# A change to a kernel

A Trainium2 kernel in raw Bass. Each change is traced through the code before it is run; then its result is given, and at the end why.

## The inputs

The reference program's inputs, by name, type and shape:

~~~text
x: float32 [32, 64, 256]
cond_64: float32 [32, 64]
mask_BxS_bf1: bool [32, 64]
L0_cond_g_norm: float32 [256]
L0_cond_Wq: float32 [256, 1024]
L0_cond_Wkv: float32 [256, 128]
L0_cond_q_scale: float32 [64]
L0_cond_k_scale: float32 [64]
L0_cond_null_attn_bias: float32 [16]
L0_cond_w0: float32 [1, 256]
L0_cond_b0: float32 [256]
L0_cond_g0: float32 [256]
L0_cond_w1: float32 [256, 256]
L0_cond_b1: float32 [256]
L0_cond_g1: float32 [256]
L0_cond_w2: float32 [256, 16]
L0_cond_b2: float32 [16]
L0_cond_Wout: float32 [1024, 256]
L0_cond_g_out: float32 [256]
L0_attn_Wq: float32 [256, 256]
L0_attn_Wk: float32 [256, 256]
L0_attn_Wv: float32 [256, 256]
L0_attn_Wo: float32 [256, 256]
L0_attn_decay_logit: float32 []
L0_attn_out_scale: float32 []
L0_cond2_wt: float32 [8, 256]
L0_cond2_wg: float32 [8, 64]
L0_cond2_w_gate: float32 [8, 256, 128]
L0_cond2_w_up: float32 [8, 256, 128]
L0_cond2_w_down: float32 [8, 128, 256]
L0_cond2_sw_gate: float32 [256, 256]
L0_cond2_sw_up: float32 [256, 256]
L0_cond2_sw_down: float32 [256, 256]
L0_ffn_W1: float32 [256, 1024]
L0_ffn_b1: float32 [1024]
L0_ffn_W2: float32 [1024, 256]
L0_ffn_b2: float32 [256]
~~~

## The kernel

This version passes the check below. Parts that the changes do not touch are left out, as marked.

~~~python
import concourse.bass as bass
from concourse import mybir
from contextlib import ExitStack
F32 = mybir.dt.float32
F32R = mybir.dt.float32r
U32 = mybir.dt.uint32
I32 = mybir.dt.int32
U8 = mybir.dt.uint8
ALU = mybir.AluOpType
ACT = mybir.ActivationFunctionType
AX_X = mybir.AxisListType.X
P = 128
B, S, D = (32, 64, 256)
T = B * S
NT = T // P
KD = D // P
H, DH = (16, 64)
HP = H // 2
NK = S + 1
QKV = H * DH + 2 * DH
# ... lines 21 to 27 left out
INTER = 1024
FB = INTER // P
G = 4
GT = T // G
TG = GT // P
SB = GT // S
BATCHES = ((0, 8), (8, 8))
NB = len(BATCHES)
CAP = T
SLOTS = 2 * T // P + E
# ... lines 38 to 41 left out
BIG = 1.5e+38
# ... lines 43 to 45 left out
def adaln_attention_ffn(nc, a, out):
    ctx = ExitStack()
    with ctx:
        def sb(name, shape, dt=F32, scope=ctx):
            return scope.enter_context(nc.sbuf_tensor(name, shape, dt))
        xs = sb('xs', [P, NT, D])
# ... lines 52 to 59 left out
        strict = sb('strict', [P, P], F32R)
# ... lines 61 to 77 left out
        first_row = sb('first_row', [P, SLOTS])
        token_id = sb('token_id', [P, NT])
        b2 = sb('b2', [P, D])
        carrier = sb('carrier', [P, 1])
        with ExitStack() as early:
            raw_w1 = sb('raw_w1', [P, KD, D], scope=early)
            raw_qkv = sb('raw_qkv', [P, KD, QKV], scope=early)
            raw_out = sb('raw_out', [P, HP, D], scope=early)
# ... lines 86 to 88 left out
        with ExitStack() as first:
            def s1(name, shape, dt=F32):
                return sb(name, shape, dt, first)
            wqkv_h = s1('wqkv_h', [P, KD, QKV], F32R)
            wqkv_l = s1('wqkv_l', [P, KD, QKV], F32R)
            stage = s1('stage', [P, 3 * D])
            wout_h = s1('wout_h', [P, HP, D], F32R)
            wout_l = s1('wout_l', [P, HP, D], F32R)
            mqk = s1('mqk', [P, KD, D])
# ... lines 98 to 106 stand in the diff
            st6 = s1('st6', [P, 2, 6])
            mv = s1('mv', [P, 2, 2])
            ve1 = s1('ve1', [P, 1])
# ... lines 110 to 121 left out
            sq = s1('sq', [P, H + 1, DH])
            ss = s1('ss', [P, H + 1])
            sc = s1('sc', [P, H + 1])
            rn = s1('rn', [P, H + 1])
            qn = s1('qn', [P, H, DH])
            kn2 = s1('kn2', [P, 2, DH])
            qT = s1('qT', [P, HP, P])
            kh = s1('kh', [P, 2, NK])
            v_same = s1('v_same', [P, 2, DH])
            v_cross = s1('v_cross', [P, 2, DH])
            sim = s1('sim', [P, H, NK])
            mx = s1('mx', [P, H])
            pe = s1('pe', [P, H, NK])
            den = s1('den', [P, H])
            rden = s1('rden', [P, H])
            pr = s1('pr', [P, H * S])
            zn = s1('zn', [P, 2, D])
            znT = s1('znT', [P, KD, P])
            uT = s1('uT', [P, KD, P])
            at = s1('at', [P, P])
            rT_h = s1('rT_h', [P, KD, P], F32R)
            rT_l = s1('rT_l', [P, KD, P], F32R)
            with ExitStack() as early2:
# ... lines 145 to 150 left out
                w2p = s2('w2p', [P, KD, H])
                relT = s2('relT', [H, 2 * DH])
                goutr = s2('goutr', [P, D])
                nulls = s2('nulls', [P, 2 * DH + H])
                nkB, nullb, nv_in = nulls[:, 0:DH], nulls[:, DH:DH + H], nulls[:, DH + H:2 * DH + H]
                nksq = s2('nksq', [P, DH])
                mask_u = s2('mask_u', [P, NT, S], U8)
# ... lines 158 to 203 left out
        w2_l = sb('w2_l', [P, FB, D], F32R)
# ... lines 205 to 215 left out
            lgT = sb('lgT', [E, 2, GT], scope=turned_logits)
        xq = sb('xq', [P, XQ, 2, D])
        yb = sb('yb', [P, 2, 2, D])
# ... lines 219 to 225 stand in the diff
                    v_rawqkv v_lower v_fold   v_decay  v_lin
                    a_sil a_qkvh a_wouth a_raw a_decay   a_tables
                    t_hT t_mlp t_fold    unit_h unit
                    mv1 ln1_ve ln1_rs ln1_nb xn xnT xnT_h xnT_l qkv sq ss ss_c rn qn kn2 v
                    kT_t kh sc7 qT_t qT sim_t biasm sim mx simc pe den rden pr
                    pT_t pT av_t oT_h oT_l wo_t mv2 ln2_ve ln2_rs ln2_nb zn
                    znT_t znT uT_t uT sc_t at rt_t rT_h rT_l vo_t x1
                    f_h f_l xb x1T_t x1T_h x1T_l f2_c cg lg_t lgT_t lgT lgs ra
                    ohs rank_t tab st_x1 one_hot inv_t ld_xq0 ld_xq1 ld_xq2 ld_xq3 st_y0 st_y1 ld_g0 ld_g1 ld_g2 ld_g3
                    bx_t bxh bxl bgu_t bg ba bh bht_t bhh bhl bdn_t by
                    gate_t up_t gs lk hw hh hl down_t p ym yv yT_t yT_h yT_l f1_t fr fh fl f2_t obuf'''.split():
            sems[n] = ctx.enter_context(nc.semaphore('s_' + n))
        counted = {}
        def upto(name):
            counted[name] = counted.get(name, 0) + 1
            return counted[name]
        def due(count):
            return max(count, 0) if isinstance(count, int) else count
# ... lines 244 to 262 left out
        def at_step(mapping, i):
            if isinstance(i, int) and i in mapping:
                mapping[i]()
        def pipeline(e, body, after={}):
# ... lines 267 to 288 left out
        def at_tile(t3, i):
            if isinstance(i, int):
                return t3[:, i, :]
            return t3[:, bass.ds(i, 1), :].rearrange('p o d -> p (o d)')
# ... lines 293 to 300 left out
        def y_buffer(s):
            return xq[:, 0, 0:tiles_of(s), :] if s == PAIRS2 - 1 else yb[:, s % 2, 0:tiles_of(s), :]
        def shared_bank(g, c):
# ... lines 304 to 310 stand in the diff
        def gathered(f, t):
            return 32 * sum(t < n for t0, n in ROUNDS[0:f + 1])
        def shared_of(f, t):
            return 2 * ((ROUNDS[f][0] + t) // TG + 1)
# ... lines 315 to 318 left out
        def _(e):
# ... lines 320 to 322 left out
            def row(name, n):
                return a[name].rearrange('(o d) -> o d', o=1).to_broadcast([n, a[name].shape[0]])
            e.dma_start(xs[:, 0:2, :], x_v[:, 0:2, :]).then_inc(sems['ld_x0'], 16)
            e.dma_start(colsc[:, 0:B2C + 1], a['cols']).then_inc(sems['ld_cols'], 16)
            e.dma_start(nulls[:, :], a['nulls'].to_broadcast([P, 2 * DH + H])).then_inc(sems['ld_cols'], 16)
            e.dma_start(raw_qkv[:, :, H * DH:QKV], kp('c_Wkv')).then_inc(sems['ld_qkv'], 16)
            e.dma_start(raw_qkv[:, :, 2 * QB:H * DH], kp('c_Wq')[:, :, 2 * QB:H * DH]).then_inc(sems['ld_qkv'], 16)
            e.dma_start(raw_qkv[:, :, 0:2 * QB], kp('c_Wq')[:, :, 0:2 * QB]).then_inc(sems['ld_q2'], 16)
            e.dma_start(mask_u[:, :, :].rearrange('p t s -> p (t s)'), a['maskp']).then_inc(sems['ld_mask'], 16)
            for n, name in enumerate(('t_Wq', 't_Wk', 't_Wv', 't_Wo')):
                e.dma_start(raw_att[:, n, :, :], kp(name)).then_inc(sems['ld_att'], 16)
            e.dma_start(goutr[:, :], row('c_g_out', P)).then_inc(sems['ld_att'], 16)
            e.dma_start(xs[:, 2:4, :], x_v[:, 2:4, :]).then_inc(sems['ld_x1'], 16)
            for j in range(2):
# ... lines 337 to 348 stand in the diff
            e.dma_start(late[:, :], a['late']).then_inc(sems['ld_late'], 16)
            e.dma_start(b2[:, :], row('f_b2', P)).then_inc(sems['ld_late'], 16)
            gate_s = a['m_sg'].rearrange('(k p) (u m) -> p k u m', p=P, m=M)
            up_s = a['m_su'].rearrange('(k p) (u m) -> p k u m', p=P, m=M)
# ... lines 353 to 356 left out
            def load_unit(gv, uv, dv, x):
                for n, v in enumerate((gv, uv)):
                    e.dma_start(stage[:, n * D:(n + 1) * D].rearrange('p (k e m) -> p k e m', k=KD, e=1), v[:, :, x, :]).then_inc(sems['ld_u'], 16)
                e.dma_start(stage[:, 2 * D:3 * D].rearrange('p (e n) -> p e n', e=1), dv[:, x, :]).then_inc(sems['ld_u'], 16)
            for u in range(NS):
                e.wait_ge(sems['unit'], due(u))
                load_unit(gate_s, up_s, down_s, bass.ds(u, 1))
            with e.Fori(0, E) as x:
                e.wait_ge(sems['unit'], due(x + NS))
                load_unit(gate_e, up_e, down_e, bass.ds(x, 1))
            x1_v = xdram.ap().rearrange('(t p) d -> p t d', p=P)
            for g in range(G):
                e.wait_ge(sems['x1'], due(TG * (g + 1)))
                e.dma_start(x1_v[:, g * TG:(g + 1) * TG, :], xs[:, g * TG:(g + 1) * TG, :]).then_inc(sems['st_x1'], 16)
# ... lines 371 to 375 left out
            for c in range(KD):
                e.dma_start(fstage[:, c, :], kp('f_W1')[:, c, :]).then_inc(sems['ld_f'], 16)
            for s in range(PAIRS2):
                store_slots(s)
                if 5 <= s < 9:
                    c, part = divmod(s - 5, 2)
                    e.wait_ge(sems['f_l'], due(c + 1))
                    e.dma_start(fstage[:, c, part * BANK:(part + 1) * BANK].rearrange('p (k n) -> p k n', n=D), kp('f_W2')[:, 2 * (s - 5):2 * (s - 5) + 2, :]).then_inc(sems['ld_f'], 16)
            for f in range(NR):
                for c, (t0, n) in enumerate(chunks(f)):
                    i = ROUNDS[f][0] + t0
                    e.wait_ge(sems['obuf'], due(2 * f + c + 1))
                    e.dma_start(out_v[:, i:i + n, :], p_all[:, i:i + n, :]).then_inc(sems['st_out'], 16)
            e.wait_ge(sems['st_out'], 16 * 2 * NR)
        @block.gpsimd
        def _(e):
            def diagonal(t, pattern, base, cm):
                return e.affine_select(out=t, in_=t, compare_op=ALU.not_equal, fill=1.0, base=base, pattern=pattern, channel_multiplier=cm)
            e.memset(half[:, :], -0.5).then_inc(sems['pc'], 1)
            e.wait_ge(sems['pc'], upto('pc'))
            for n, v in enumerate((EPS, -1.0)):
                e.memset(fixed[:, n:n + 1], v)
            e.memset(posrow[:, :], 1.0).then_inc(sems['pc'], 1)
            e.wait_ge(sems['pc'], upto('pc'))
            e.iota(posrow[0:1, 0:DH], pattern=[[-1, DH]], base=S - 1, channel_multiplier=0, allow_small_or_imprecise_dtypes=True).then_inc(sems['pc'], 1)
            e.wait_ge(sems['pc'], upto('pc'))
            e.memset(ident[:, :], 0.0).then_inc(sems['pc'], 1)
            e.wait_ge(sems['pc'], upto('pc'))
            diagonal(ident[:, :], [[-1, P]], 0, 1).then_inc(sems['pc'], 1)
            e.wait_ge(sems['pc'], upto('pc'))
            def position_norm(n):
                e.wait_ge(sems['v_ln'], due(n + 1))
# ... lines 408 to 414 stand in the diff
                e.wait_ge(sems['pc'], upto('pc'))
                e.affine_select(out=before, in_=before, compare_op=ALU.is_gt, fill=0.0, base=0, pattern=[[S, 2], [1, S]], channel_multiplier=-1).then_inc(sems['pc'], 1)
                e.wait_ge(sems['pc'], upto('pc'))
                e.tensor_copy(strict[:, :].rearrange('p (a b) -> p a b', b=S), before).then_inc(sems['pc'], 1)
# ... lines 419 to 427 stand in the diff
                e.memset(cg[:, :, :, :], 0.0).then_inc(sems['pc'], 1)
                e.wait_ge(sems['pc'], upto('pc'))
                e.memset(pair_of[:, :], 0.0).then_inc(sems['pc'], 1)
                e.wait_ge(sems['pc'], upto('pc'))
                diagonal(pair_of[:, :].rearrange('p (a b) -> p a b', b=S), [[-1, 2], [0, S]], 0, 1).then_inc(sems['pc'], 1)
                e.wait_ge(sems['pc'], upto('pc'))
                e.iota(iota_j[:, :], pattern=[[1, SLOTS]], base=0, channel_multiplier=0, allow_small_or_imprecise_dtypes=True).then_inc(sems['pc'], 1)
                e.wait_ge(sems['pc'], upto('pc'))
                for n in range(WORD):
                    e.memset(powers[:, :].rearrange('p (w n) -> p w n', n=WORD)[:, :, n:n + 1], float(E ** n)).then_inc(sems['pc'], 1)
                    e.wait_ge(sems['pc'], upto('pc'))
                for b in range(NB):
                    e.memset(rmask[b][:, :, :], 1.0).then_inc(sems['pc'], 1)
                    e.wait_ge(sems['pc'], upto('pc'))
                    e.memset(rmask[b][:, :, 0:1], 0.0).then_inc(sems['pc'], 1)
                    e.wait_ge(sems['pc'], upto('pc'))
                e.memset(at[:, :], 0.0).then_inc(sems['pc'], 1)
                e.wait_ge(sems['pc'], upto('pc'))
                e.iota(decay[:, :], pattern=[[-1, P]], base=-1, channel_multiplier=1, allow_small_or_imprecise_dtypes=True).then_inc(sems['pc'], 1)
                e.wait_ge(sems['pc'], upto('pc'))
                e.iota(iota_e[:, :], pattern=[[1, E]], base=0, channel_multiplier=0, allow_small_or_imprecise_dtypes=True).then_inc(sems['p_const'], 1)
                e.wait_ge(sems['p_const'], upto('p_const'))
            def after_norm0():
# ... lines 451 to 453 left out
                e.tensor_tensor(col(NRN), col(NSS), half[:, 0:1], ALU.pow).then_inc(sems['p_tables'], 1)
                e.wait_ge(sems['p_tables'], upto('p_tables'))
                late_constants()
            def after_first_projection():
                e.wait_ge(sems['rn'], NB3)
                e.wait_ge(sems['ln1_nb'], 2)
# ... lines 460 to 466 stand in the diff
                mask_bias(0)
            after_keys = {0: first_bias}
            def after_first_scores():
                e.wait_ge(sems['t_fold'], 3)
                e.wait_ge(sems['a_wouth'], 1)
                e.wait_ge(sems['t_mlp'], 3)
                e.wait_ge(sems['v_rawqkv'], due(NB3))
            def mask_decay():
                e.wait_ge(sems['a_decay'], 3)
                e.affine_select(out=decay[:, :], in_=decay[:, :], compare_op=ALU.is_gt, fill=0.0, base=0, pattern=[[-1, P]], channel_multiplier=1).then_inc(sems['p_tables'], 1)
                e.wait_ge(sems['p_tables'], upto('p_tables'))
            def after_second_scores():
# ... lines 479 to 485 stand in the diff
            position_norm(0)
            def body(i, par, live, part):
                if live(0):
                    e.wait_ge(sems['rn'], due(NB3 * (i + 1)))
                    e.wait_ge(sems['ln1_nb'], due(i + 2 if live(1) else NT))
                    if not (isinstance(i, int) and i == 0):
                        e.wait_ge(sems['biasm'], due(i + 1))
                    e.wait_ge(sems['pr'], due(i - 1))
                at_step(after_keys, i)
                if live(-1):
                    e.wait_ge(sems['rden'], due(i))
                    e.wait_ge(sems['pT_t'], due(2 * (i - 1)))
                    e.tensor_tensor(pr[:, :].rearrange('p (h k) -> p h k', h=H), pe[:, :, 0:S], rden[:, :].rearrange('p (h o) -> p h o', o=1).to_broadcast([P, H, S]), ALU.mult).then_inc(sems['pr'], 1)
                if live(-2):
                    e.wait_ge(sems['mv2'], due(2 * (i - 1)))
                    e.tensor_tensor(nm2[:, :], mv[:, 1, 0:1], fixed[:, 1:2], ALU.mult)
                    e.tensor_tensor(ve2[:, :], mv[:, 1, 1:2], fixed[:, 0:1], ALU.add).then_inc(sems['ln2_ve'], 1)
# ... lines 503 to 506 left out
                    e.tensor_tensor(nb2[:, :], nm2[:, :], rs2[:, :], ALU.mult).then_inc(sems['ln2_nb'], 1)
                if part is not None and part[1] == 1:
                    split_unit(part[0])
                if live(0):
                    e.wait_ge(sems['mx'], due(i + 1))
                    e.tensor_tensor(sim[:, :, :], sim[:, :, :], mx[:, :].rearrange('p (h o) -> p h o', o=1).to_broadcast([P, H, NK]), ALU.subtract).then_inc(sems['simc'], 1)
# ... lines 513 to 517 left out
                if live(2):
                    e.wait_ge(sems['mv1'], due(2 * (i + 3)))
                    e.tensor_tensor(nm1[:, :], mv[:, 0, 0:1], fixed[:, 1:2], ALU.mult)
                    e.tensor_tensor(ve1[:, :], mv[:, 0, 1:2], fixed[:, 0:1], ALU.add).then_inc(sems['ln1_ve'], 1)
# ... lines 522 to 525 left out
                    e.tensor_tensor(nb1[:, :], nm1[:, :], rs1[:, :], ALU.mult).then_inc(sems['ln1_nb'], 1)
# ... lines 527 to 530 left out
            e.iota(first_row[:, :], pattern=[[P, SLOTS]], base=0, channel_multiplier=0, allow_small_or_imprecise_dtypes=True)
            e.iota(token_id[:, :], pattern=[[P, NT]], base=0, channel_multiplier=1, allow_small_or_imprecise_dtypes=True).then_inc(sems['pc'], 1)
            upto('pc')
            split_unit(U - 1)
            def gather_x(s):
# ... lines 536 to 538 left out
                for t in range(tiles_of(s)):
                    e.indirect_dma_start(out=xq[:, s % XQ, t, :], out_offset=None, in_=xdram.ap()[:, :], in_offset=bass.IndirectOffsetOnAxis(ap=token_at[:, 2 * s + t:2 * s + t + 1], axis=0)).then_inc(sems[f'ld_xq{s % XQ}'], 16)
            e.wait_ge(sems['tab'], 1)
            e.wait_ge(sems['st_x1'], 16 * G)
            for s in range(PAIRS2):
                gather_x(s)
# ... lines 545 to 572 stand in the diff
            e.dma_start(raw_w1[:, :, :], a['c_w1'].rearrange('(k p) n -> p k n', p=P)).then_inc(sems['ld_mlp'], 16)
            e.dma_start(w2p[:, :, :], a['c_w2'].rearrange('(k p) n -> p k n', p=P)).then_inc(sems['ld_mlp'], 16)
            e.wait_ge(sems['pc'], 1)
            e.activation(spare[:, :], half[:, 0:1], ACT.Silu)
            e.wait_ge(sems['ld_cols'], 16 * 2)
# ... lines 578 to 583 left out
            def qkv_upper(c):
                for k in range(KD):
                    last = e.activation(wqkv_h[:, k, c * QB:(c + 1) * QB], raw_qkv[:, k, c * QB:(c + 1) * QB], ACT.Copy, scale=col(GN + k))
                last.then_inc(sems['a_qkvh'], 1)
            def before_first_squares():
                e.wait_ge(sems['ld_qkv'], 16 * 2)
                qkv_upper(2)
                e.wait_ge(sems['ld_q2'], 16 * 1)
# ... lines 592 to 594 left out
            def wout_upper():
                e.wait_ge(sems['ld_out'], 16 * 4)
                e.activation(wout_h[:, :, :], raw_out[:, :, :], ACT.Copy).then_inc(sems['a_wouth'], 1)
# ... lines 598 to 606 left out
            def wvo_upper():
                e.wait_ge(sems['t_fold'], 3)
                for k in range(KD):
                    last = e.activation(wvo_h[:, k, :], bank[6][:, k * D:(k + 1) * D], ACT.Copy, scale=col(GOS + k))
                last.then_inc(sems['a_tables'], 1)
                e.wait_ge(sems['a_tables'], upto('a_tables'))
            def raw_copy(n):
                quarter = slice((2 + n) * HP // 4, (3 + n) * HP // 4)
                e.wait_ge(sems['v_fold'], 1 + KD)
                e.wait_ge(sems['v_lower'], 2 + n)
                e.activation(bank[7][:, :].rearrange('p (c n) -> p c n', n=D), raw_out[:, quarter, :], ACT.Copy).then_inc(sems['a_raw'], 1)
            before_squares = {-1: before_first_squares, 0: lambda: [wvo_upper(), raw_copy(0)], NT: lambda: x_upper(1)}
            after_square = ({-1: decay_exp}, {-1: decay_log}, {})
            def decay_power():
                e.wait_ge(sems['v_decay'], 3)
                e.activation(decay[:, :], decay[:, :], ACT.Exp, scale=col(LND)).then_inc(sems['a_decay'], 1)
                e.wait_ge(sems['a_decay'], upto('a_decay'))
            def wt_upper():
                e.wait_ge(sems['ld_late'], 16 * 2)
                e.activation(wt_h[:, :, :], wt_raw[:, :, :], ACT.Copy).then_inc(sems['a_tables'], 1)
                e.wait_ge(sems['a_tables'], upto('a_tables'))
            def body(i, par, live, part):
                if live(1):
                    e.wait_ge(sems['ln1_nb'], due(i + 2))
                    e.wait_ge(sems['xnT'], due(i + 1))
                    e.activation(xn[:, :], at_tile(xs, i + 1), ACT.Identity, bias=nb1[:, 0:1], scale=rs1[:, 0:1]).then_inc(sems['xn'], 1)
                if live(0):
                    e.wait_ge(sems['kT_t'], due(i + 1))
                    e.activation(kh[:, :, 0:S], bank[0][:, 0:P].rearrange('p (b s) -> p b s', b=2), ACT.Copy, scale=col(KQS)).then_inc(sems['kh'], 1)
                    for n, c in enumerate((1, 0)):
                        e.wait_ge(sems['qT_t'], due(2 * i + n + 1))
                        e.activation(qT[:, 4 * c:4 * c + 4, :], bank[4 + c][:, :].rearrange('p (b t) -> p b t', b=4), ACT.Copy).then_inc(sems['qT'], 1)
                if live(1):
                    e.wait_ge(sems['xnT'], due(i + 2))
                    e.wait_ge(sems['qkv'], due(NB3 * (i + 1)))
                    e.activation(xnT_h[:, :, :], bank[0][:, 0:D].rearrange('p (k t) -> p k t', k=KD), ACT.Copy).then_inc(sems['xnT_h'], 1)
                if live(-3):
                    e.wait_ge(sems['rt_t'], due(i - 2))
                    e.wait_ge(sems['vo_t'], due(i - 3))
                    e.activation(rT_h[:, :, :], bank[7][:, 0:D].rearrange('p (k t) -> p k t', k=KD), ACT.Copy).then_inc(sems['rT_h'], 1)
                if live(-1):
                    e.wait_ge(sems['av_t'], due(2 * (i - 1)))
                    for c in range(2):
                        e.wait_ge(sems['pT_t'], due(2 * (i - 1) + c + 1))
                        e.activation(pT[:, 4 * c:4 * c + 4, :], bank[4 + c][:, :].rearrange('p (b t) -> p b t', b=4), ACT.Copy).then_inc(sems['pT'], 1)
                if live(-2):
                    e.wait_ge(sems['ln2_nb'], due(i - 1))
                    e.wait_ge(sems['rt_t'], due(i - 3))
                    e.activation(zn[:, par, :], bank[6][:, 0:D], ACT.Identity, bias=nb2[:, 0:1], scale=rs2[:, 0:1]).then_inc(sems['zn'], 1)
                def z_copy():
                    e.wait_ge(sems['znT_t'], due(i - 1))
                    e.wait_ge(sems['sc_t'], due(i - 2))
                    e.activation(znT[:, :, :], bank[0][:, 0:D].rearrange('p (k t) -> p k t', k=KD), ACT.Copy).then_inc(sems['znT'], 1)
# ... lines 660 to 671 left out
                if live(-1):
                    e.wait_ge(sems['wo_t'], due(i - 1))
                    for r in range(2):
                        e.wait_ge(sems['av_t'], due(2 * (i - 1) + r + 1))
                        e.activation(oT_h[:, 4 * r:4 * r + 4, :], bank[6 + r][:, :].rearrange('p (c t) -> p c t', c=4), ACT.Identity, bias=col(NVC)).then_inc(sems['oT_h'], 1)
                if live(1):
# ... lines 678 to 680 left out
                    e.activation(kn2[:, :, :], bank[NB3][:, QB - 2 * DH:QB - DH].rearrange('p (o d) -> p o d', o=1).to_broadcast([P, 2, DH]), ACT.Copy, scale=rn[:, H:H + 1]).then_inc(sems['kn2'], 1)
                if live(0):
                    e.wait_ge(sems['simc'], due(i + 1))
                    e.wait_ge(sems['pr'], due(i))
                    e.activation(pe[:, :, :], sim[:, :, :], ACT.Exp).then_inc(sems['pe'], 1)
                if live(-2):
                    e.wait_ge(sems['uT_t'], due(i - 1))
                    e.activation(uT[:, :, :], bank[5][:, 0:D].rearrange('p (k t) -> p k t', k=KD), ACT.Copy).then_inc(sems['uT'], 1)
                if part is not None and part[1] == 0:
                    u = part[0]
                    e.wait_ge(sems['ld_u'], 48 * (u + 1))
                    e.activation(at_tile(wu_h, u), stage[:, :], ACT.Copy).then_inc(sems['unit_h'], 1)
            def split_dense(c):
                e.wait_ge(sems['ld_f'], 16 * (2 if c < KD else 6))
                dst = w1_h[:, c, :] if c < KD else w2_h[:, (c - KD) * 4:(c - KD) * 4 + 4, :].rearrange('p k n -> p (k n)')
                e.activation(dst, fstage[:, c % 2, :], ACT.Copy).then_inc(sems['f_h'], 1)
            def x_upper(g):
                for k in range(KD):
                    e.wait_ge(sems['x1T_t'], due(KD * g + k + 1))
                    e.activation(x_parts(g, k)[0], bank[2 + k][:, :], ACT.Copy).then_inc(sems['x1T_h'], 1)
            def router_exp(b):
                t0, n = BATCHES[b]
                e.wait_ge(sems['lgs'], due(b + 1))
                e.activation(le[:, t0:t0 + n, :], lg[:, t0:t0 + n, :], ACT.Exp, scale=0.5).then_inc(sems['ra'], 1)
            def first_x():
                e.wait_ge(sems['lg_t'], 1)
                e.activation(cg[:, :, 0, :], bank[1][0:2, 0:NT * E].rearrange('p (t e) -> p t e', e=E), ACT.Copy).then_inc(sems['cg'], 1)
# ... lines 708 to 710 left out
            def unit_gate(n):
                e.wait_ge(sems['gate_t'], due(n + 1))
                e.wait_ge(sems['lk'], due(n))
                e.activation(gs[:, :], gate_bank(n)[:, :], ACT.Copy, scale=0.01).then_inc(sems['gs'], 1)
# ... lines 715 to 784 left out
            def y_upper(f):
                cols = slice(0, ROUNDS[f][1] * P)
                for k in range(KD):
                    e.wait_ge(sems['yT_t'], due(KD * f + k + 1))
                    e.wait_ge(sems['f1_t'], due(FB * f))
                    e.activation(yT_h[:, k, cols], bank[k][:, cols], ACT.Copy).then_inc(sems['yT_h'], 1)
            y_upper(0)
            shared_out(3)
            for f in range(NR):
                cols = slice(0, ROUNDS[f][1] * P)
                for j in range(FB):
                    e.wait_ge(sems['f1_t'], due(FB * f + j + 1))
                    e.wait_ge(sems['down_t'], due(NU))
                    if j >= 2:
                        e.wait_ge(sems['f2_t'], due((FB - 1) * f + j - 1))
                    else:
                        e.wait_ge(sems['f2_c'], due(2 * f))
                    e.activation(hh[:, j % 2, cols], bank[4 + j % 2][:, cols], ACT.Relu, bias=b1c[:, j:j + 1]).then_inc(sems['fh'], 1)
                    e.wait_ge(sems['fl'], due(FB * f + j - 1))
                    e.activation(hw[:, j % 2, cols], bank[4 + j % 2][:, cols], ACT.Relu, bias=b1c[:, j:j + 1]).then_inc(sems['fr'], 1)
# ... lines 805 to 807 left out
        def _(e):
            e.wait_ge(sems['pc'], 5)
            hidden = [bank[5][0:DH, 0:D], bank[7][0:DH, 0:D]]
            def position_stats(n):
# ... lines 812 to 816 left out
                e.tensor_scalar(col(LNV, DH), mv[0:DH, 1, 1:2], EPS, None, ALU.add).then_inc(sems['v_ln'], 1)
                e.wait_ge(sems['v_ln'], upto('v_ln'))
            def position_scale(n):
                e.wait_ge(sems['p_ln'], due(n + 1))
                e.tensor_scalar(h0[:, :], hidden[n], mv[0:DH, 1, 0:1], col(LNR, DH), ALU.subtract, ALU.mult).then_inc(sems['v_hn'], 1)
# ... lines 822 to 829 left out
            def after_first_stats():
                e.wait_ge(sems['ld_cols'], 16 * 2)
                e.tensor_scalar(col(KQS), col(KSC), col(QSC), 8.0, ALU.mult, ALU.mult).then_inc(sems['vc'], 1)
                e.wait_ge(sems['vc'], upto('vc'))
                e.tensor_scalar(col(NX), col(DLG), -1.0, None, ALU.mult).then_inc(sems['vc'], 1)
                e.wait_ge(sems['vc'], upto('vc'))
                for k in range(KD):
                    e.tensor_tensor(col(GOS + k), col(GO + k), col(OSC), ALU.mult).then_inc(sems['vc'], 1)
# ... lines 838 to 841 left out
            def after_first_xn():
                e.tensor_copy(nv_all[:, :], nv_in).then_inc(sems['vc'], 1)
                e.wait_ge(sems['vc'], upto('vc'))
                e.tensor_tensor(nksq[:, :], nkB, nkB, ALU.mult).then_inc(sems['vc'], 1)
# ... lines 846 to 857 left out
            def bias_table():
                e.wait_ge(sems['t_mlp'], 3)
                e.tensor_scalar(relT[:, 0:DH], bank[7][0:H, 0:DH], col(B2C, H), None, ALU.add).then_inc(sems['v_lin'], 1)
                e.wait_ge(sems['v_lin'], upto('v_lin'))
                e.wait_ge(sems['p_tables'], 1)
                e.tensor_scalar(col(NKK), col(NKC), col(NRN), col(KQS), ALU.mult, ALU.mult).then_inc(sems['v_null'], 1)
                e.wait_ge(sems['v_null'], upto('v_null'))
            def fold_qk():
# ... lines 866 to 869 left out
                for k in range(KD):
                    e.scalar_tensor_tensor(mqk[:, k, :], bank[7][:, k * D:(k + 1) * D], col(GO + k), goutr[:, :], ALU.mult, ALU.mult).then_inc(sems['v_fold'], 1)
                    e.wait_ge(sems['v_fold'], upto('v_fold'))
            def decay_rate():
# ... lines 874 to 877 left out
                e.wait_ge(sems['vc'], upto('vc'))
                e.wait_ge(sems['a_decay'], 2)
                e.tensor_scalar(col(LND), col(LNA), col(MXN), -1.0, ALU.add, ALU.mult).then_inc(sems['v_decay'], 1)
# ... lines 881 to 886 stand in the diff
                quarter = slice((2 + n) * HP // 4, (3 + n) * HP // 4)
                e.wait_ge(sems['a_raw'], n + 1)
                e.tensor_tensor(wout_l[:, quarter, :], bank[7][:, :].rearrange('p (c n) -> p c n', n=D), wout_h[:, quarter, :].bitcast(F32), ALU.subtract).then_inc(sems['v_lower'], 1)
                e.wait_ge(sems['v_lower'], upto('v_lower'))
            def decay_sum():
                e.wait_ge(sems['a_decay'], 1)
                e.tensor_scalar(col(EX1), col(EXA), 1.0, None, ALU.add).then_inc(sems['v_decay'], 1)
                e.wait_ge(sems['v_decay'], upto('v_decay'))
            def decay_ready():
                e.wait_ge(sems['p_tables'], 3)
            before_second_sums = {-1: lambda: [bias_table(), decay_sum()]}
            before_retrieval = {0: lambda: wvo_lower(), 1: lambda: wout_lower_quarter(1), 3: decay_ready}
            def wvo_lower():
                e.wait_ge(sems['a_tables'], 1)
                for k in range(KD):
                    last = e.scalar_tensor_tensor(wvo_l[:, k, :], bank[6][:, k * D:(k + 1) * D], col(GOS + k), wvo_h[:, k, :].bitcast(F32), ALU.mult, ALU.subtract)
# ... lines 903 to 918 left out
            def body(i, par, live, part):
# ... lines 920 to 933 left out
                    last.then_inc(sems['at'], 1)
                if live(0):
                    e.wait_ge(sems['biasm'], due(i + 1))
                    e.wait_ge(sems['pe'], due(i))
                    for m in range(NB3):
                        e.wait_ge(sems['sim_t'], due(NB3 * i + m + 1))
                        e.tensor_tensor(score_part(sim, m), score_bank(m), score_part(biasm, m), ALU.add).then_inc(sems['sim'], 1)
# ... lines 941 to 957 left out
                if live(2):
                    if isinstance(i, int):
                        e.wait_ge(sems['ld_x0' if i + 2 < 2 else 'ld_x1' if i + 2 < 4 else 'ld_x2'], 16 * 1)
# ... lines 961 to 972 left out
                if live(-1):
                    for r in range(2):
                        e.wait_ge(sems['oT_h'], due(2 * (i - 1) + r + 1))
                        e.scalar_tensor_tensor(oT_l[:, 4 * r:4 * r + 4, :], bank[6 + r][:, :].rearrange('p (c t) -> p c t', c=4), col(NVC), oT_h[:, 4 * r:4 * r + 4, :].bitcast(F32), ALU.add, ALU.subtract).then_inc(sems['oT_l'], 1)
                if live(-3):
                    e.wait_ge(sems['vo_t'], due(i - 2))
                    e.tensor_tensor(at_tile(xs, i - 3), bank[4][:, 0:D], at_tile(xs, i - 3), ALU.add).then_inc(sems['x1'], 1)
# ... lines 980 to 991 left out
                    e.wait_ge(sems['pr'], due(i))
# ... lines 993 to 1009 left out
            def router_logits(b):
                t0, n = BATCHES[b]
# ... lines 1012 to 1020 left out
            def router_top(b, between=None):
                t0, n = BATCHES[b]
# ... lines 1023 to 1042 left out
            def router_places(b):
                t0, n = BATCHES[b]
# ... lines 1045 to 1051 left out
            def router_weights(b):
                t0, n = BATCHES[b]
# ... lines 1054 to 1061 left out
            def places_one_hot(b):
                t0, n = BATCHES[b]
# ... lines 1064 to 1067 left out
                    e.wait_ge(sems['pc'], counted['pc'])
                e.tensor_tensor(place_of[:, ts, :, :], iota_p[:, :].rearrange('p (a b q) -> p a b q', a=1, b=1).to_broadcast([P, n, 2, P]), topf[:, ts, 2:4].rearrange('p t (r o) -> p t r o', o=1).to_broadcast([P, n, 2, P]), ALU.is_equal).then_inc(sems['one_hot'], 1)
            def slots_one_hot(b):
                t0, n = BATCHES[b]
# ... lines 1072 to 1183 left out
            def mix_first(f, t):
# ... lines 1185 to 1187 left out
                e.scalar_tensor_tensor(yg[:, f % 2, 0, t, :], yg[:, f % 2, 0, t, :], topw[:, i, 0:1], p_all[:, i, :], ALU.mult, ALU.add).then_inc(sems['ym'], 1)
            def mix_second(f, t):
                i = ROUNDS[f][0] + t
                e.wait_ge(sems['ym'], due(i + 1))
                e.scalar_tensor_tensor(yg[:, f % 2, 0, t, :], yg[:, f % 2, 1, t, :], topw[:, i, 1:2], yg[:, f % 2, 0, t, :], ALU.mult, ALU.add).then_inc(sems['yv'], 1)
# ... lines 1193 to 1201 left out
            for f in range(NR):
                cols = slice(0, ROUNDS[f][1] * P)
                ahead = ROUNDS[f + 1][1] if f + 1 < NR else 0
                for j in range(FB):
                    e.wait_ge(sems['fr'], due(FB * f + j + 1))
# ... lines 1207 to 1213 left out
                e.wait_ge(sems['xb'], ROUNDS[f][0] + ROUNDS[f][1])
                for c, (t0, n) in enumerate(chunks(f)):
                    i = ROUNDS[f][0] + t0
                    e.wait_ge(sems['f2_c'], due(2 * f + c + 1))
                    e.tensor_tensor(p_all[:, i:i + n, :], bank[6 + c][:, 0:n * D].rearrange('p (t n) -> p t n', t=n), xs[:, i:i + n, :], ALU.add).then_inc(sems['obuf'], 1)
        @block.tensor
        def _(e):
            e.wait_ge(sems['pc'], 5)
            e.wait_ge(sems['ld_rows'], 16 * 1)
# ... lines 1223 to 1239 left out
            def first_hidden():
                e.wait_ge(sems['ld_mlp'], 16 * 2)
# ... lines 1242 to 1245 left out
                    e.wait_ge(sems['pc'], 7)
# ... lines 1247 to 1252 left out
            def after_first_projection():
                e.wait_ge(sems['ld_att'], 16 * 5)
# ... lines 1255 to 1262 left out
                last.then_inc(sems['t_fold'], 1)
                e.wait_ge(sems['v_fold'], 1)
                for i in range(KD):
# ... lines 1266 to 1285 stand in the diff
                        e.wait_ge(sems['qn'], due(NB3 * i + (NB3, 2)[c]))
                        for j in range(4):
                            h = 8 * c + 2 * j
                            last = e.transpose(bank[4 + c][:, j * P:(j + 1) * P], qn[:, h:h + 2, :].rearrange('p h d -> p (h d)'), ident[:, :])
                        last.then_inc(sems['qT_t'], 1)
                if live(-2):
                    e.wait_ge(sems['oT_l'], due(2 * (i - 1)))
                    for c in range(HP):
                        last = e.matmul(bank[6][:, 0:D], oT_l[:, c, :], wout_h[:, c, :], start=False, stop=c == HP - 1)
# ... lines 1295 to 1301 left out
                at_step(after_xnT, i)
                if live(-3):
                    e.wait_ge(sems['uT'], due(i - 2))
                    e.wait_ge(sems['oT_l'], due(2 * (i - 1) if live(-2) else 2 * NT))
# ... lines 1306 to 1311 stand in the diff
                if live(-3):
                    for b in range(2):
                        own = slice(b * S, (b + 1) * S)
                        last = e.matmul(bank[7][own, own], znT[:, 1, own], uT[:, 1, own], start=False, stop=True)
                    last.then_inc(sems['sc_t'], 1)
                def score(r, c):
                    dst, lo = score_place(r, c)
                    head = slice(r * DH, (r + 1) * DH)
                    for b in range(2):
                        last = e.matmul(dst[b * S:(b + 1) * S, lo:lo + NK], qT[head, c, b * S:(b + 1) * S], kh[head, b, :], start=True, stop=True)
# ... lines 1322 to 1331 left out
                    e.wait_ge(sems['at'], due(i - 2))
# ... lines 1333 to 1338 left out
                if live(-1):
                    e.wait_ge(sems['pr'], due(i))
                    e.wait_ge(sems['qT'], due(2 * (i + 1) if live(0) else 2 * NT))
                    e.wait_ge(sems['xnT_l'], due(i + 2 if live(1) else NT))
                    for c in range(2):
                        for j in range(4):
                            h = 8 * c + 2 * j
                            last = e.transpose(bank[4 + c][:, j * P:(j + 1) * P], pr[:, h * S:(h + 2) * S], ident[:, :])
# ... lines 1347 to 1352 left out
                def z_transpose():
                    e.wait_ge(sems['zn'], due(i - 1))
                    e.wait_ge(sems['xnT_l'], due(i + 2 if live(1) else NT))
# ... lines 1356 to 1361 stand in the diff
                        e.wait_ge(sems['sim'], due(NB3 * (i + 1)))
                        at_step(before_bank[m], i)
                        if m == NB3 - 1 and live(-1):
                            weighted_sum_ready()
                        for k in range(KD):
                            last = split_passes(e, bank[1 + c][:, 0:QB], (xnT_h[:, k, :], xnT_l[:, k, :]), (wqkv_h[:, k, c * QB:(c + 1) * QB], wqkv_l[:, k, c * QB:(c + 1) * QB]), k == 0, k == KD - 1)
# ... lines 1368 to 1370 left out
                at_step(before_values, i)
# ... lines 1372 to 1477 left out
                e.wait_ge(sems['ld_late'], 16 * 2)
# ... lines 1479 to 1587 left out
            def y_transpose(f):
                e.wait_ge(sems['yT_l'], due(KD * f))
                t0, n = ROUNDS[f]
# ... lines 1591 to 1616 left out
                e.wait_ge(sems['fh'], due(FB * f + j + 1))
# ... lines 1618 to 1668 left out
    values = {short: np.asarray(inputs[name]) for short, name in _SHORT.items()}
# ... lines 1670 to 1682 left out
~~~

## The check

Each version is built for the chip and then run in the instruction-level simulator with its race detector on. The run must end, and the outputs must be finite and agree with the reference within bounds. A version can fail by a data race, a semaphore race, a deadlock, NaN or inf, wrong values, a read of memory that it has not written, or a refusal by the build. The simulator fills memory that was never written with NaN and refuses most reads of bytes that still belong to an earlier tile.

## Change 1, to the kernel above

~~~diff
--- before.py
+++ after.py
@@ -98,9 +98,9 @@
             wvo_h = s1('wvo_h', [P, KD, D], F32R)
             wvo_l = s1('wvo_l', [P, KD, D], F32R)
             nv_all = s1('nv_all', [P, DH])
-            bias = s1('bias', [P, H, S])
+            bias = s1('bias', [P, H, NK])
             biasm = s1('biasm', [P, H, NK])
-            mneg = s1('mneg', [P, NT, S])
+            mneg = s1('mneg', [P, NT, NK])
             decay = s1('decay', [P, P])
             colsc = s1('colsc', [P, 32])
             half = s1('half', [P, H + 1])
@@ -219,7 +219,7 @@
         bank = [ctx.enter_context(nc.psum_tensor(f'bank{i}', [P, BANK], F32)) for i in range(8)]
         xdram = nc.dram_tensor('tokens_x', (T, D), F32, kind='Internal')
         ydram = nc.dram_tensor('slot_y', (USED * P, D), F32, kind='Internal')
-        rel_dram = nc.dram_tensor('rel_scratch', (S, H, S), F32, kind='Internal')
+        rel_dram = nc.dram_tensor('rel_scratch', (H, 2 * DH), F32, kind='Internal')
         sems = {}
         for n in '''ld_x0 ld_x1 ld_x2 ld_rows ld_qkv ld_q2 ld_out ld_att ld_mlp ld_cols ld_mask ld_late st_rel ld_bias ld_u ld_f st_out
                     pc vc p_const p_tables p_ln    v_null  v_ln v_hn
@@ -304,7 +304,8 @@
             return bank[(2 if g < G - 1 else 6) + c]
         def tiles_of(s):
             return min(2, USED - 2 * s)
-        ROUNDS = ((0, 2), (2, 4), (6, 4), (10, 4), (14, 2))
+        ROUNDS = ((0, 2), (2, 2), (4, 4), (8, 4), (12, 2), (14, 2))
+        AHEAD = 3
         NR = len(ROUNDS)
         def chunks(f):
             return ((0, 2), (2, 2)) if ROUNDS[f][1] == TG else ((0, 1), (1, 1))
@@ -337,12 +338,12 @@
                 for r in range(2):
                     e.dma_start(raw_out[j * DH:(j + 1) * DH, 4 * r:4 * r + 4, :], a['c_Wout'].rearrange('(j c r d) n -> j r d c n', j=2, c=4, r=2)[j, r]).then_inc(sems['ld_out'], 16)
             e.wait_ge(sems['v_lin'], 1)
-            ladder = relT[:, S - 1:2 * S - 1]
-            ladder = bass.AP(tensor=ladder.tensor, offset=ladder.offset, ap=[ladder.ap[0], [-1, S], [1, S]])
-            e.dma_start(rel_dram.ap().rearrange('i h j -> h i j'), ladder).then_inc(sems['st_rel'], 16)
+            e.dma_start(rel_dram.ap(), relT[:, :]).then_inc(sems['st_rel'], 16)
             e.wait_ge(sems['st_rel'], 16 * 1)
+            first_row = rel_dram.ap()[:, S - 1:2 * S - 1]
+            ladder = bass.AP(tensor=first_row.tensor, offset=first_row.offset, ap=[[-1, S], [2 * DH, H], [1, S]])
             for b in range(2):
-                e.dma_start(bias[b * S:(b + 1) * S, :, :], rel_dram.ap()).then_inc(sems['ld_bias'], 16)
+                e.dma_start(bias[b * S:(b + 1) * S, :, 0:S], ladder).then_inc(sems['ld_bias'], 16)
             e.wait_ge(sems['ld_bias'], 16 * 2)
             e.dma_start(xs[:, 4:NT, :], x_v[:, 4:NT, :]).then_inc(sems['ld_x2'], 16)
             e.wait_ge(sems['p_const'], 1)
@@ -408,7 +409,7 @@
                 e.tensor_tensor(col(LNR, DH), col(LNV, DH), half[0:DH, 0:1], ALU.pow).then_inc(sems['p_ln'], 1)
                 e.wait_ge(sems['p_ln'], upto('p_ln'))
             def constants():
-                before = mneg[:, 0:2, :]
+                before = mneg[:, 0:2, 0:S]
                 e.memset(before, 1.0).then_inc(sems['pc'], 1)
                 e.wait_ge(sems['pc'], upto('pc'))
                 e.tensor_copy(ones[:, :].rearrange('p (a b) -> p a b', b=S), before).then_inc(sems['pc'], 1)
@@ -419,9 +420,11 @@
                 e.wait_ge(sems['pc'], upto('pc'))
                 e.memset(relT[:, :], -BIG).then_inc(sems['pc'], 1)
                 e.wait_ge(sems['pc'], upto('pc'))
+                e.memset(mneg[:, :, S:NK], 0.0).then_inc(sems['pc'], 1)
+                e.wait_ge(sems['pc'], upto('pc'))
             def late_constants():
                 e.wait_ge(sems['ld_mask'], 16 * 1)
-                e.tensor_scalar(mneg[:, :, :], mask_u[:, :, :], -1.0, BIG, ALU.add, ALU.mult).then_inc(sems['pc'], 1)
+                e.tensor_scalar(mneg[:, :, 0:S], mask_u[:, :, :], -1.0, BIG, ALU.add, ALU.mult).then_inc(sems['pc'], 1)
                 e.wait_ge(sems['pc'], upto('pc'))
                 e.memset(zrow[:, :], 0.0).then_inc(sems['pc'], 1)
                 e.wait_ge(sems['pc'], upto('pc'))
@@ -460,7 +463,7 @@
                 e.wait_ge(sems['v_null'], 2)
                 e.tensor_copy(kh[:, :, S], colsc[:, NKK:NKK + 1].to_broadcast([P, 2])).then_inc(sems['p_tables'], 1)
                 e.wait_ge(sems['p_tables'], upto('p_tables'))
-                e.tensor_copy(biasm[:, :, S:NK], nullb.rearrange('p (h o) -> p h o', o=1)).then_inc(sems['pc'], 1)
+                e.tensor_copy(bias[:, :, S:NK], nullb.rearrange('p (h o) -> p h o', o=1)).then_inc(sems['pc'], 1)
                 e.wait_ge(sems['pc'], upto('pc'))
             def first_bias():
                 e.wait_ge(sems['ld_bias'], 16 * 2)
@@ -479,7 +482,7 @@
                 e.wait_ge(sems['v_lower'], 4)
             def mask_bias(i):
                 e.wait_ge(sems['sim'], due(NB3 * i))
-                e.tensor_tensor(biasm[:, :, 0:S], bias[:, :, :], (mneg[:, i:i + 1, :] if isinstance(i, int) else mneg[:, bass.ds(i, 1), :]).to_broadcast([P, H, S]), ALU.add).then_inc(sems['biasm'], 1)
+                e.tensor_tensor(biasm[:, :, :], bias[:, :, :], (mneg[:, i:i + 1, :] if isinstance(i, int) else mneg[:, bass.ds(i, 1), :]).to_broadcast([P, H, NK]), ALU.add).then_inc(sems['biasm'], 1)
             def split_unit(u):
                 e.wait_ge(sems['unit_h'], due(u + 1))
                 e.tensor_tensor(at_tile(wu_l, u), stage[:, :], at_tile(wu_h, u).bitcast(F32), ALU.subtract).then_inc(sems['unit'], 1)
@@ -545,28 +548,27 @@
             def gather(f, t):
                 if f >= 1:
                     e.wait_ge(sems[f'ld_g{t}'], gathered(f - 1, t))
+                if f >= AHEAD:
+                    e.wait_ge(sems['fh'], due(FB * (f - 1) + t + 1))
                 if f >= 2:
-                    e.wait_ge(sems['fh'], due(FB * (f - 1) + t + 1))
                     e.wait_ge(sems['yT_t'], due(KD * (f - 1)))
                 i = ROUNDS[f][0] + t
                 for r in range(2):
                     e.indirect_dma_start(out=yg[:, f % 2, r, t, :], out_offset=None, in_=ydram.ap()[:, :], in_offset=bass.IndirectOffsetOnAxis(ap=yrow[:, i, r:r + 1], axis=0)).then_inc(sems[f'ld_g{t}'], 16)
-            def add_bias(f):
-                t0, n = ROUNDS[f]
-                for t in range(t0, t0 + n):
-                    e.tensor_tensor(xs[:, t, :], xs[:, t, :], b2[:, :], ALU.add).then_inc(sems['xb'], 1)
+            def add_bias(t):
+                e.tensor_tensor(xs[:, t, :], xs[:, t, :], b2[:, :], ALU.add).then_inc(sems['xb'], 1)
             for c in range(2):
                 e.wait_ge(sems[f'st_y{c}'], 16 * (PAIRS2 // 2))
             for t in range(ROUNDS[0][1]):
                 gather(0, t)
             e.wait_ge(sems['ld_late'], 16 * 2)
             e.wait_ge(sems['x1T_l'], KD * G)
-            for f in range(NR):
-                if f + 1 < NR:
-                    for t in range(ROUNDS[f + 1][1]):
-                        gather(f + 1, t)
-                e.wait_ge(sems['fh'], due(FB * f + TG + 1))
-                add_bias(f)
+            for f in range(1, NR):
+                for t in range(ROUNDS[f][1]):
+                    add_bias(ROUNDS[f][0] + t - 2)
+                    gather(f, t)
+            for t in range(NT - 2, NT):
+                add_bias(t)
         @block.scalar
         def _(e):
             e.dma_start(rows[:, :], a['rows']).then_inc(sems['ld_rows'], 16)
@@ -881,6 +883,7 @@
                 e.wait_ge(sems['v_decay'], upto('v_decay'))
             def wout_lower_half():
                 e.wait_ge(sems['a_wouth'], 1)
+                e.wait_ge(sems['p_tables'], 2)
                 e.tensor_tensor(wout_l[:, 0:HP // 2, :], raw_out[:, 0:HP // 2, :], wout_h[:, 0:HP // 2, :].bitcast(F32), ALU.subtract).then_inc(sems['v_lower'], 1)
                 e.wait_ge(sems['v_lower'], upto('v_lower'))
             def wout_lower_quarter(n):
@@ -1266,20 +1269,32 @@
                     for k in range(KD):
                         last = e.matmul(bank[6][:, i * D:(i + 1) * D], raw_att[:, 2, k, i * P:(i + 1) * P], woT[:, k, :], start=k == 0, stop=k == KD - 1)
                 last.then_inc(sems['t_fold'], 1)
+                keep_clock(6)
                 e.wait_ge(sems['p_tables'], 2)
             def folded():
                 e.wait_ge(sems['v_lower'], 4)
             before_bank[NB3 - 1][1] = folded
+            def keep_clock(n):
+                for _ in range(n):
+                    e.matmul(bank[0][:, D:2 * D], strict[:, :], wqkv_h[:, 0, 0:D], start=True, stop=True)
+            before_output = {2: lambda: keep_clock(12)}
+            before_keys = {1: lambda: keep_clock(16)}
+            before_queries = {1: lambda: keep_clock(4)}
+            before_scores = {0: lambda: keep_clock(4)}
+            before_projection = {0: lambda: keep_clock(10)}
             def body(i, par, live, part):
+                at_step(before_output, i)
                 if live(-2):
                     e.wait_ge(sems['oT_h'], due(2 * (i - 1)))
                     e.wait_ge(sems['oT_l'], due(2 * (i - 1) - 1))
                     for c in range(HP):
                         upper_passes(e, bank[6][:, 0:D], (wout_h[:, c, :], wout_l[:, c, :]), oT_h[:, c, :], c == 0)
+                at_step(before_keys, i)
                 if live(0):
                     e.wait_ge(sems['kn2'], due(i + 1))
                     e.wait_ge(sems['znT'], due(i - 2))
                     e.transpose(bank[0][:, 0:P], kn2[:, :, :].rearrange('p a d -> p (a d)'), ident[:, :]).then_inc(sems['kT_t'], 1)
+                    at_step(before_queries, i)
                     e.wait_ge(sems['x1'], due(i - 3))
                     e.wait_ge(sems['uT'], due(i - 2))
                     for c in (1, 0):
@@ -1306,6 +1321,7 @@
                     for b in range(2):
                         own = slice(b * S, (b + 1) * S)
                         e.matmul(bank[7][own, own], znT[:, 0, own], uT[:, 0, own], start=True, stop=False)
+                at_step(before_scores, i)
                 if live(0):
                     e.wait_ge(sems['kh'], due(i + 1))
                     e.wait_ge(sems['qT'], due(2 * i + 2))
@@ -1356,6 +1372,7 @@
                     for k in range(KD):
                         last = e.transpose(bank[0][:, k * P:(k + 1) * P], zn[:, par, k * P:(k + 1) * P], ident[:, :])
                     last.then_inc(sems['znT_t'], 1)
+                at_step(before_projection, i)
                 if live(1):
                     e.wait_ge(sems['xnT_l'], due(i + 2))
                     for m, c in enumerate(BANKS3):
~~~

### Trace

1. The hunks in order.
 - `bias` and `mneg` gain one column (64 bytes per partition each).
 - `rel_dram` becomes (H, 128).
 - `ROUNDS` becomes six rounds, with `AHEAD = 3`.
 - The sync queue stores all of `relT` and reads a ladder from DRAM into `bias[..., 0:S]`.
 - `constants` uses `mneg[:, 0:2, 0:S]` and gains a `pc` memset of column S.
 - The null bias goes into `bias`, and `mask_bias` covers NK columns.
 - `gather` and `add_bias` are reordered (`xb`, `fh`, `yT_t`, `ld_g*`).
 - Vector's `wout_lower_half` gains `p_tables` >= 2.
 - TensorE gains `keep_clock`, dummy matmuls into `bank[0][:, D:2 * D]`, at six places.

2. Ladder. Is the address right? `first_row` starts at column 63, and the steps are `[-1, S], [2 * DH, H], [1, S]`, so element (i, h, j) is 63 - i + 128h + j. The old one was `relT[h, 63 - i + j]`, the same value. The lowest offset is 0 and the highest is 63 + 15*128 + 63 = 2046 of 2048. Column 127 of `relT`, newly stored, was set by `e.memset(relT[:, :], -BIG)`. The load waits for `st_rel` 16, so it follows the store. The local `first_row` hides the SBUF tensor only inside the sync function.

3. Null column. `bias[:, :, S:NK]` is written on GpSimd with a `pc` wait, and `first_bias` waits for `ld_bias` 32 before `mask_bias(0)`. The DMAs write 0:64 and the copy writes column 64, so they are disjoint. `mneg[:, :, S:NK]` is memset to 0.0 and the later mask write touches only 0:S, so the sum in column 64 is the null bias. `biasm` is rewritten under the same `sim` >= 3i wait as before. The added `pc` increment comes after increments 6 and 7 (`before`, `ones`), so the literal waits of 5 and 7 keep their meaning.

4. Rounds. The starts and counts (0,2), (2,2), (4,4), (8,4), (12,2), (14,2) cover 16 tiles. Can Vector's `xb` wait starve?
 - Round 0 needs 2: tiles 0 and 1 are added in trip f=1.
 - Round 1 needs 4: f=2 adds tiles 2..5, and its gathers wait only for `yT_t` >= 2.
 - Round 2 needs 8: f=3 adds 6, gathers with `fh` >= 17, then adds 7. `fh` 17 is the first step of round 2, which needs round 0's `xb` 2, already given.
 - Round 4 needs 14: in f=5 the gather waits for `fh` >= 33, the first step of round 4, while round 3 needed 12, reached in f=4.
 - The tail adds 14 and 15.
 No cycle appears in the printed lines.

5. Does a gather overwrite live data with the `fh` wait gone at f=2? It writes `yg[:, 0]`, last used by round 0. `yT_t` >= KD*(f - 1) = 2 says round 0 has been transposed, which follows both mixes. That closes it. The indirect DMAs on each `ld_g{t}` are separated by the `gathered(f - 1, t)` wait. `add_bias` no longer waits for `fh`, but `st_x1` and `x1T_l` >= KD*G already stand before the first add.

6. `wout_lower_half` waits for `p_tables` 2, which GpSimd raises after `rn` 3, `ln1_nb` 2 and `v_null` 2. Its place among Vector's calls is left out, so no cycle can be shown.

7. `keep_clock` operands. `strict` and `wqkv_h` are both F32R, and the output is 256 fp32 columns in one bank, which is legal. `wqkv_h[:, 0, 0:D]` lies in block 0, read by the first projection before the first call. `strict` precedes the `relT` memset on GpSimd with `pc` waits, and `bias_table` rewrites `relT` only after `t_mlp` 3; the exact call order is left out.

8. Bank 0 is also used for other things: `kT` in 0:128 and `xnT`, `znT` in 0:256. The columns are disjoint from 256:512. Does that suffice? The Trainium skill's PSUM page says no: TensorE writing one bank and quadrant while ScalarE or VectorE reads it is a collision even at disjoint columns, and ordering is owed by bank and quadrant. Every call must therefore be ordered against the readers of bank 0.

9. Calls that close. `before_output` at 2 and `before_keys` at 1 follow the preceding body's `e.wait_ge(sems['xnT_l'], due(i + 2))`, and no `znT` transpose is live at i = 0 or 1. The lower part subtracts the upper one, so `xnT_l` covers both readers. `keep_clock(6)` after the first projection has `xnT_l` >= 1 behind it.

10. `before_queries` at 1. TensorE issues `e.transpose(bank[0][:, 0:P], ...).then_inc(sems['kT_t'], 1)`, taking `kT_t` to 2, and then at once four matmuls into `bank[0][:, D:2 * D]` on all partitions. ScalarE in body 1 does `e.wait_ge(sems['kT_t'], due(i + 1))`, that is 2, and reads `bank[0][:, 0:P]` into `kh`. Does anything hold the matmuls until the read ends? TensorE's `e.wait_ge(sems['kh'], due(i + 1))` comes only later, before the scores. Does anything hold ScalarE until the matmuls end? The next signal it needs is `kT_t`, raised before them. The two accesses are unordered in one bank and all four quadrants.

11. `before_projection` at 0 stands just before `e.wait_ge(sems['xnT_l'], due(i + 2))`, that is 2. The readers of tile 1's `xnT` in bank 0, ScalarE's `xnT_h` copy and the subtraction behind `xnT_l`, may still be running while ten matmuls write that bank. The waits printed between the transpose and this point do not name `xnT_l` 2 at i = 0, since `live(-1)` and `live(-2)` are false there. `before_scores` at 0 also stands before this wait; the exact place of the transpose is in left-out lines.

12. Weighing. The address change, the null column and the rounds hold on the printed lines. The Vector wait on `p_tables` 2 is an unseen risk. The dummy matmuls write bank 0 while ScalarE reads it in body 1, with no semaphore between them, and again around the projection in body 0. The bytes are disjoint, so only a bank-level view reports it, and the check counts a PSUM bank conflict as a race. The forecast is a data race, first met at the early pipeline steps, around `before_projection` in body 0 or the `kh` read in body 1.

Verdict before the run: it fails with a data race (chance of passing: 30 in 100).

### Result

The version was refused by the build.

~~~text
ValueError: I-72: neuron-cc cannot compile the DMA traced at kernel.py:346. Its source access pattern on rel_scratch is [[-1, 64], [128, 16], [1, 64]] ([step, count] in elements, after Bass reshaped it to match the other side), starting at element 63. Dim 0 has a step of -1, and only a later dim may step backwards through DRAM. Issue one DMA for each step of dim 0, or copy in forward order and reorder afterwards (a matmul with a flipped identity reverses the partitions of finite values).
  line 1698, in kernel: r = run_bass_kernel_spmd(nc, [arrays], core_ids=[0])
~~~

## Trying a fix

The build refuses the load of `bias` because its source on `rel_scratch` steps backwards in dim 0: [[-1, 64], [128, 16], [1, 64]], starting at element 63. These numbers are those of the new `ladder`: `[-1, S]` for the query row i, `[2 * DH, H]` for the head and `[1, S]` for j, from column `S - 1`. Step 2 checked the values and that 63 - i + 128h + j stays inside the table, not the sign of dim 0's step. The destination takes its partitions from dim 0, so i cannot move to a later dim of this load. With the compact table i and j need opposite signs; a forward i would make j run backwards, one element per descriptor. A repair has to put the backward step in a later dim. The store can do that: its dim 0 is the head, and the SBUF read of `relT` may step i backwards behind it. Single-row loads would need 128 DMAs.

~~~diff
--- before.py
+++ after.py
@@ -220,5 +220,5 @@
         xdram = nc.dram_tensor('tokens_x', (T, D), F32, kind='Internal')
         ydram = nc.dram_tensor('slot_y', (USED * P, D), F32, kind='Internal')
-        rel_dram = nc.dram_tensor('rel_scratch', (H, 2 * DH), F32, kind='Internal')
+        rel_dram = nc.dram_tensor('rel_scratch', (S, H, S), F32, kind='Internal')
         sems = {}
         for n in '''ld_x0 ld_x1 ld_x2 ld_rows ld_qkv ld_q2 ld_out ld_att ld_mlp ld_cols ld_mask ld_late st_rel ld_bias ld_u ld_f st_out
@@ -339,10 +339,10 @@
                     e.dma_start(raw_out[j * DH:(j + 1) * DH, 4 * r:4 * r + 4, :], a['c_Wout'].rearrange('(j c r d) n -> j r d c n', j=2, c=4, r=2)[j, r]).then_inc(sems['ld_out'], 16)
             e.wait_ge(sems['v_lin'], 1)
-            e.dma_start(rel_dram.ap(), relT[:, :]).then_inc(sems['st_rel'], 16)
+            ladder = relT[:, S - 1:2 * S - 1]
+            ladder = bass.AP(tensor=ladder.tensor, offset=ladder.offset, ap=[ladder.ap[0], [-1, S], [1, S]])
+            e.dma_start(rel_dram.ap().rearrange('i h j -> h i j'), ladder).then_inc(sems['st_rel'], 16)
             e.wait_ge(sems['st_rel'], 16 * 1)
-            first_row = rel_dram.ap()[:, S - 1:2 * S - 1]
-            ladder = bass.AP(tensor=first_row.tensor, offset=first_row.offset, ap=[[-1, S], [2 * DH, H], [1, S]])
             for b in range(2):
-                e.dma_start(bias[b * S:(b + 1) * S, :, 0:S], ladder).then_inc(sems['ld_bias'], 16)
+                e.dma_start(bias[b * S:(b + 1) * S, :, 0:S], rel_dram.ap()).then_inc(sems['ld_bias'], 16)
             e.wait_ge(sems['ld_bias'], 16 * 2)
             e.dma_start(xs[:, 4:NT, :], x_v[:, 4:NT, :]).then_inc(sems['ld_x2'], 16)
~~~

The store is again the one that the passing kernel built, and both loads now read DRAM forwards in every dim. One store and two loads remain, so the counts 16 and 32 hold, and the loads still leave column S to the null bias. Scratch in DRAM grows, SBUF does not. The refusal may have hidden the bank 0 conflict that steps 10 and 11 describe; whether the detector reports disjoint columns is the main risk. Chance of passing: 62 in 100.

The patched version failed with a data race.

~~~text
PsumBankConflict: PSUM bank conflict (core 0): Activation READ(bank0) and the earlier PE WRITE(bank0) both use PSUM bank 0, partitions 0-31, and nothing orders them: the earlier instruction is PE instruction #63 and engine Activation is only synchronized with PE instructions through #59. Two engines may not access one 2048-byte PSUM bank within the same 32-partition quadrant at the same time, reads included and whether or not their bytes overlap (here partitions 0-127 on PE and 0-127 on Activation): the bank is one single-ported RAM per partition and the hardware does not arbitrate. On trn2 the NEFF runs to completion and NRT reports TRAINIUM_NC_ERROR_TYPE_PSUM_COLLISION (NRT_EXEC_COMPLETED_WITH_ERR, code 1004), a colliding read can return corrupted data and a colliding Activation or DVE write is mostly dropped; measured for every pairing of a PE write, an Activation read or write and a DVE read or write in one block, clean across quadrants and across banks. Order the two with a semaphore wait, or put them on different banks. (neuron-cc's scheduler fences such pairs, in a pass concou
~~~

### A second try, on top of the first

The refusal is gone, so the first cause was right; the bank 0 conflict that it hid now shows, and the message is cut. PE instruction #63 wrote bank 0; Activation, the reader, is synchronized with PE only through #59. That leaves four instructions, #60 to #63, the count of `keep_clock(4)`. Likely #59 is the last transpose of tile 1's `xnT`, in left-out lines before `at_step(before_scores, i)` at i = 0, and the read is the `xnT_h` copy. Steps 10 and 11 name the same slip at `before_queries` and `before_projection`. A repair has to put each call after the old readers of bank 0 and before the next transpose into it. The start of the body does so for scores and queries; the printed `xnT_l` wait does so for the projection. An `xnT_l` wait before the scores might deadlock, since Vector's order is left out.

~~~diff
--- before.py
+++ after.py
@@ -1291,9 +1291,10 @@
                         upper_passes(e, bank[6][:, 0:D], (wout_h[:, c, :], wout_l[:, c, :]), oT_h[:, c, :], c == 0)
                 at_step(before_keys, i)
+                at_step(before_queries, i)
+                at_step(before_scores, i)
                 if live(0):
                     e.wait_ge(sems['kn2'], due(i + 1))
                     e.wait_ge(sems['znT'], due(i - 2))
                     e.transpose(bank[0][:, 0:P], kn2[:, :, :].rearrange('p a d -> p (a d)'), ident[:, :]).then_inc(sems['kT_t'], 1)
-                    at_step(before_queries, i)
                     e.wait_ge(sems['x1'], due(i - 3))
                     e.wait_ge(sems['uT'], due(i - 2))
@@ -1322,5 +1323,4 @@
                         own = slice(b * S, (b + 1) * S)
                         e.matmul(bank[7][own, own], znT[:, 0, own], uT[:, 0, own], start=True, stop=False)
-                at_step(before_scores, i)
                 if live(0):
                     e.wait_ge(sems['kh'], due(i + 1))
@@ -1373,7 +1373,7 @@
                         last = e.transpose(bank[0][:, k * P:(k + 1) * P], zn[:, par, k * P:(k + 1) * P], ident[:, :])
                     last.then_inc(sems['znT_t'], 1)
-                at_step(before_projection, i)
                 if live(1):
                     e.wait_ge(sems['xnT_l'], due(i + 2))
+                    at_step(before_projection, i)
                     for m, c in enumerate(BANKS3):
                         e.wait_ge(sems['sim'], due(NB3 * (i + 1)))
~~~

At the start of bodies 0 and 1 the preceding `xnT_l` wait covers bank 0's readers, and the next `kh` read waits for `kT_t`, raised behind the dummies. The projection call now has `xnT_l` 2 and `kh` 1 behind it, with the same `kT_t` ahead. No wait is added and the moved matmuls raise no semaphore, so no new deadlock arises. What remains is a later fault in the rounds or the gathers, which the run never reached, or a hidden reader of bank 0. Chance of passing: 77 in 100.

The patched version passed the check.

The run confirms that the forward loads pass the build and that the moved dummy matmuls raise no conflict; the patched version was not run on a chip. Both faults are cured with no added wait. The compact `rel_dram` with its expansion on the load is given up, and the dummy matmuls of `before_scores` and `before_queries` now run earlier. That the reported writes came from `before_scores` was guessed across left-out lines; no moved call was tested alone. Neither repair was the only one, though the tries write "has to": the first message also allows a forward copy that is reordered afterwards, and the second allows different banks.

## Why change 1 failed

Two faults stood in the change. The build's rule comes from its first message: in a DMA source in DRAM "only a later dim may step backwards". Before the change the -1 stood behind `ladder.ap[0]`, the partition dim of `relT`, and the reload from `rel_dram.ap()` ran forward.

The second rule is on the Trainium skill's PSUM page: TensorE writing a bank and ScalarE reading it in the same 32-partition quadrant need an order between them, even at disjoint columns. Before the change there were no dummy matmuls. What TensorE wrote to bank 0 in the printed lines of the early bodies was a transpose whose semaphore ScalarE waits for before it reads. A dummy matmul issued behind such a transpose raises no semaphore, so that wait does not cover it.

On a chip. The build refuses this version, so no program exists and nothing reaches a chip.

The trace in hindsight. Step 2 missed the refusal. It checked values and bounds, both right, and did not ask whether a DMA may lead with a negative step. The visible hint was the removed line, which kept -1 in dim 1 behind `ladder.ap[0]`; the change moved it to the front.

Steps 8, 10 and 11 were right to suspect `keep_clock`: once the refusal was gone, the run reported a bank 0 conflict, and it counted as a data race, as step 12 said. The reported call was likely `before_scores` in body 0, which step 11 mentions without settling its place; the calls at `before_queries` and `before_projection` were moved too, with no run that tested either alone. Step 12 still forecast the wrong first failure, since the build refusal comes before any run, and its statement that the address change holds is false and rests on what step 2 left out. Step 4 says that the gathers of f=2 wait only for `yT_t` >= 2, but `gather` also waits there for `ld_g{t}`; its conclusion does not change, since that wait is for gathers issued earlier.

To carry over. When a change moves a reversed DMA access from SBUF to DRAM, or reorders its dims, check which dim carries the negative step: the build refused a step of -1 in dim 0 of a DRAM source, while the passing kernel reversed in a later dim behind the partition dim. A refusal can hide a second fault, so a race that the trace has found, such as writes to a PSUM bank that another engine is reading, still has to be mended.
